# A change to a kernel

A Trainium2 kernel in Tile. Each change is traced through the code before it is run; then its result is given, and at the end why.

## The inputs

From the reference program:

~~~python
kernel_name = 'mk_gnn_preln_d2_gnn_r8_32da44'
~~~

The reference program's inputs, by name, type and shape:

~~~text
x: float32 [6250, 64]
src: int32 [200000]
dst: int32 [200000]
edge_attr_64: float32 [200000, 64]
L0_gnn_W: float32 [64, 64]
L0_gnn_b: float32 [64]
L1_gnn_msg_W1: float32 [192, 64]
L1_gnn_msg_b1: float32 [64]
L1_gnn_msg_W2: float32 [64, 64]
L1_gnn_msg_b2: float32 [64]
L1_gnn_upd_W1: float32 [128, 64]
L1_gnn_upd_b1: float32 [64]
L1_gnn_upd_W2: float32 [64, 64]
L1_gnn_upd_b2: float32 [64]
~~~

## The kernel

This version passes the check below. Parts that the changes do not touch are left out, as marked.

~~~python
from contextlib import ExitStack
import concourse.bass as bass
import concourse.tile as tile
from concourse import bass_isa, mybir
from concourse.bass import ds
from concourse.masks import make_identity
from concourse._compat import with_exitstack
F32 = mybir.dt.float32
BF16 = mybir.dt.bfloat16
F16 = mybir.dt.float16
I32 = mybir.dt.int32
I16 = mybir.dt.int16
AF = mybir.ActivationFunctionType
ALU = mybir.AluOpType
AX = mybir.AxisListType
PSUM = bass.MemoryType.PSUM
DRAM = bass.MemoryType.DRAM
DVE = mybir.EngineType.DVE
P = 128
J = 8
CE = P * J
RP, RB, RI = 125, 16, 100
G = 4
GS = 192
NS = 21
SJ = 30
SE = P * SJ
CAP = 128
RW_ = 72
# ... lines 30 to 48 left out
):
    nc = tc.nc
    N, D = x.shape
    (E,) = src.shape
    NQ = N // P
    LAST = N - NQ * P
    Q = NQ + 1
    NP = (Q + 1) * P
    C = -(-E // CE)
    TAIL = E - CE
    DONE = ((C - 1) * CE - TAIL) // J
    assert 0 < LAST < P and E > CE and ((C - 1) * CE - TAIL) % J == 0
    EB = NS * SE
    CD = -(-(E - EB) // CE)
    DDONE = (EB + (CD - 1) * CE - TAIL) // J
    assert EB < TAIL and (EB + (CD - 1) * CE - TAIL) % J == 0
    assert RP * RB * RI == E
    NB = -(-(Q * P // G) // P)
    PW = P // (2 * G)
    KA, KB = Q * G, Q * 2 * G
    EPS = 1e-5
    NG = 7
    STEPS = NG + 2
    groups = [(q, min(4, Q - q)) for q in range(0, Q, 4)]
    def reach(e):
        return e * N // E - 48
# ... lines 75 to 101 left out
    const = ctx.enter_context(tc.tile_pool(name="const", bufs=1))
    dram = ctx.enter_context(tc.tile_pool(name="dram", bufs=1, space=DRAM))
    def edges(v, c0, c1, e0=0):
        return v[e0 + c0 * CE : e0 + c1 * CE].rearrange("(c p j) -> p c j", p=P, j=J)
    def tail(v):
        return v[TAIL:E].rearrange("(p j) -> p j", j=J)
    def blocks(step, end=Q):
        return [(q, min(step, end - q)) for q in range(0, end, step)]
    def bank(psum, bufs=3):
        return psum.tile([P, 512], F32, name="bank", bufs=bufs)
    table0 = dram.tile([Q * P, D], F32, name="table0")
    table1 = dram.tile([Q * P, D], F32, name="table1")
    sorted_ = [dram.tile([CAP * Q + SE, RW_], F32, name=f"sorted{s}") for s in range(NS)]
    KS = 8
    CS = 2 * GS
    bits_d = [dram.tile([4, PW, KS, CS], BF16, name=f"bits{b}") for b in range(NB)]
    keep = tc.tile_pool(name="keep", bufs=1)
    kp = keep.__enter__()
    xs = const.tile([P, Q, D], F32, name="xs")
    x1 = xs
    dis = const.tile([P, Q], F32, name="dis")
    hT = const.tile([D + 1, NP], F32, name="hT")
    srcd = const.tile([P, CD, J], I32, name="srcd")
    sel = const.tile([P, CD, J], F32, name="sel")
    nsel = const.tile([P, CD], F32, name="nsel")
    ends = const.tile([P, 2, CD], F32, name="ends")
    at_i = const.tile([1, NS + CD], I32, name="at_i")
    more_i = const.tile([1, 1], I32, name="more_i")
    h0 = kp.tile([P, Q, D], F32, name="h0")
    key_a = kp.tile([P, NB * P], F32, name="key_a")
    key_b = kp.tile([P, NB * P // 2], F32, name="key_b")
    table = kp.tile([P, PW, P], BF16, name="table")
    hs = kp.tile([P, Q, 3, D], BF16, name="hs")
    bad_i = kp.tile([1, 1], I32, name="bad_i")
    flag = kp.tile([P, NS + 1], F32, name="flag")
    bits = kp.tile([P, NS, SJ, 2], I32, name="bits")
    hib = kp.tile([P, NS, SJ], BF16, name="hib")
    zero = kp.tile([P, 7 * RW_], F32, name="zero")
    upper_b = kp.tile([P, P], BF16, name="upper_b")
    top = kp.tile([P, P], F32, name="top")
    want = kp.tile([P, NS + CD], F32, name="want")
    more = kp.tile([P, 10], F32, name="more")
    def clear(s, b):
        if s < NS:
            nc.sync.dma_start(
                sorted_[s][: CAP * Q].rearrange("(r b h) d -> r b (h d)", b=Q // 7, h=7)[:, b],
                zero[:CAP])
    def set_dis(pool, pdeg):
        deg = pool.tile([P, Q], F32, name="deg1")
        nc.vector.tensor_scalar(deg, pdeg, 1.0, None, op0=ALU.add)
        nc.scalar.activation(deg, deg, AF.Sqrt)
        nc.vector.reciprocal(dis, deg)
    def gs_block(psum, gs, q, n):
        ph = psum.tile([P, 8, D], F32, name="ph", bufs=2)
        for i in range(n):
            nc.tensor.matmul(ph[:, i, :], hT[:D, (q + i) * P : (q + i + 1) * P], w0_sb,
                             start=True, stop=True)
        nc.vector.tensor_tensor(gs[:, q : q + n, :], ph[:, :n, :],
                                dis[:, q : q + n, None].to_broadcast([P, n, D]), ALU.mult)
    with tc.tile_pool(name="pre", bufs=1) as pre, \
         tc.tile_pool(name="pre_ps", bufs=2, space=PSUM) as psum, \
         tc.manual_schedule(engines={mybir.EngineType.PE, DVE, mybir.EngineType.Activation,
                                     mybir.EngineType.SP, mybir.EngineType.Pool}):
        def few(n):
            return psum.tile([P, 512], F32, name="few")[:, :n]
        runs = pre.tile([P, RB, RI], I32, name="runs")
        dstr = runs[:RP]
        nc.sync.dma_start(dstr, dst.rearrange("(p b i) -> p b i", b=RB, i=RI))
        dstb = pre.tile([P, NS, SJ], I32, name="dstb")
        srcb = pre.tile([P, NS, SJ], I32, name="srcb")
# ... lines 172 to 178 left out
        w0_sb = const.tile([D, D], F32, name="w0_sb")
        nc.sync.dma_start(w0_sb, w0)
        b0_sb = const.tile([P, D], F32, name="b0_sb")
        nc.sync.dma_start(b0_sb, b0[None, :].to_broadcast([P, D]))
        w1a = const.tile([D, D], F32, name="w1a")
        nc.sync.dma_start(w1a, mw1[:D])
        def with_bias(name, w, b):
            t = const.tile([D + 1, D], F32, name=name)
            nc.sync.dma_start(t[:D], w)
            nc.sync.dma_start(t[D : D + 1], b[None, :])
            return t
# ... lines 190 to 192 left out
        w1e = const.tile([P, 2 * D], F32, name="w1e")
# ... lines 194 to 196 left out
        u1 = const.tile([D, 2, D], F32, name="u1")
        nc.sync.dma_start(u1, uw1.rearrange("(h p) d -> p h d", p=D))
        ub1_sb = const.tile([D, 1], F32, name="ub1_sb")
        nc.sync.dma_start(ub1_sb, ub1[:, None])
        ident = const.tile([P, P], F32, name="ident")
        make_identity(nc, ident)
        iota = const.tile([P, P], F32, name="iota")
        nc.gpsimd.iota(iota, pattern=[[1, P]], base=0, channel_multiplier=0,
                       allow_small_or_imprecise_dtypes=True)
        ti = pre.tile([P, 4], I32, name="ti")
        nc.gpsimd.iota(ti[:, :1], pattern=[[0, 1]], base=0, channel_multiplier=1)
        num = pre.tile([P, P], I32, name="num")
        nc.gpsimd.iota(num, pattern=[[1, P]], base=0, channel_multiplier=0)
        first_i = pre.tile([P, 1], I32, name="first_i")
        nc.gpsimd.iota(first_i, pattern=[[0, 1]], base=0, channel_multiplier=G)
        gb_i = pre.tile([P, NB], I32, name="gb_i")
        nc.gpsimd.iota(gb_i, pattern=[[G * P, NB]], base=-1, channel_multiplier=G)
        iota_k = const.tile([P, KB], F16, name="iota_k")
        nc.gpsimd.iota(iota_k, pattern=[[1, KB]], base=1, channel_multiplier=0,
                       allow_small_or_imprecise_dtypes=True)
        nc.gpsimd.memset(zero, 0.0)
        ones_b = pre.tile([P, P], BF16, name="ones_b")
# ... lines 219 to 224 left out
        most = pre.tile([P, NS], F32, name="most")
# ... lines 226 to 229 left out
        for i in range(3):
            t = pre.tile([P, 2, KS, GS], BF16, name=f"lows{i}")
            nc.gpsimd.memset(t[:, :, KS - 1, :], 1.0)
            lows.append(t)
        eps_sb = const.tile([P, 1], F32, name="eps_sb")
        nc.vector.memset(eps_sb, EPS)
        ones = const.tile([P, P], F32, name="ones")
        nc.vector.memset(ones, 1.0)
        nc.vector.memset(more_i, 1)
        excess = pre.tile([P, NB, G + 2], F32, name="excess")
        nc.vector.memset(excess[:, :, G + 1], 0.0)
        less = pre.tile([P, G + 1], F32, name="less")
        for k in range(G + 1):
            nc.vector.memset(less[:, k : k + 1], -float(k))
        upper = pre.tile([P, P], F32, name="upper")
# ... lines 245 to 248 left out
        iota_h = const.tile([P, P], BF16, name="iota_h")
        nc.vector.tensor_copy(iota_h, iota)
        ident_h = pre.tile([P, P], F16, name="ident_h")
        nc.vector.tensor_copy(ident_h, ident)
        ident_b = const.tile([P, P], BF16, name="ident_b")
        nc.vector.tensor_copy(ident_b, ident)
        low = pre.tile([P, P], BF16, name="low")
        low_i = pre.tile([P, P], I32, name="low_i")
# ... lines 257 to 261 left out
        tf = pre.tile([P, 4], F32, name="tf")
        nc.vector.tensor_copy(tf[:, :3], ti[:, 1:4])
        quarter = pre.tile([P, 4], F32, name="quarter")
        nc.vector.tensor_scalar(quarter, iota[:, :4], tf[:, 2:3], None, op0=ALU.is_equal)
        gbase = pre.tile([P, NB], F32, name="gbase")
        nc.vector.tensor_copy(gbase, gb_i)
        odd_i = pre.tile([P, 2], I32, name="odd_i")
        nc.vector.tensor_scalar(odd_i[:, :1], first_i, G, None, op0=ALU.bitwise_and)
        nc.vector.tensor_scalar(odd_i[:, 1:], first_i, P - 1, None, op0=ALU.bitwise_and)
        odd = pre.tile([P, 2], F32, name="odd")
        nc.vector.tensor_copy(odd, odd_i)
        QB = 4 * NB
        fi = pre.tile([RP, 2, RB], I32, name="fi")
# ... lines 275 to 277 left out
        ff = pre.tile([RP, 2, RB], BF16, name="ff")
        nc.vector.tensor_copy(ff, fi)
        under = pre.tile([RP, RB, P], BF16, name="under")
        at_q = pre.tile([RP, RB, QB], BF16, name="at_q")
        over_q = pre.tile([RP, RB, QB], BF16, name="over_q")
# ... lines 283 to 292 left out
        c1 = pre.tile([P, NB, 4], F32, name="c1")
        nc.vector.tensor_tensor(c1, pc1.rearrange("p (b j) -> p b j", j=4),
                                quarter[:, None, :].to_broadcast([P, NB, 4]), ALU.mult)
        at_run = pre.tile([P, NB], F32, name="at_run")
# ... lines 297 to 299 left out
        at_run_i = pre.tile([P, NB], I32, name="at_run_i")
# ... lines 301 to 305 left out
        fewer = pre.tile([P, NB], F32, name="fewer")
        gstart = pre.tile([P, NB], I32, name="gstart")
        gsrc = pre.tile([P, NB, GS], I32, name="gsrc")
        gdst = pre.tile([P, NB, GS], I32, name="gdst")
        def begin(b0_, n):
            s = slice(b0_, b0_ + n)
            lt = pre.tile([P, 3, RI], F32, name="lt")
            nc.vector.tensor_tensor(lt[:, :n], runs[:, s],
                                    gbase[:, s, None].to_broadcast([P, n, RI]), ALU.is_le)
            nc.vector.tensor_reduce(fewer[:, s], lt[:, :n], AX.X, ALU.add)
            nc.vector.tensor_add(fewer[:, s], fewer[:, s], at_run[:, s])
            nc.vector.tensor_scalar(gstart[:, s], fewer[:, s], float(E - GS), None, op0=ALU.min)
        begins = blocks(3, NB)
        nbit = pre.tile([P, KS, P], I32, name="nbit")
# ... lines 320 to 327 left out
        own = pre.tile([P, 2, P], F32, name="own")
# ... lines 329 to 337 left out
        pair = pre.tile([P, PW], F32, name="pair")
# ... lines 339 to 342 left out
        mean = pre.tile([P, Q], F32, name="mean")
# ... lines 344 to 348 left out
        xc = pre.tile([P, Q, D], F32, name="xc")
# ... lines 350 to 359 left out
        def offsets(b0_, n):
            s = slice(b0_, b0_ + n)
            d4 = d4s[b0_] = gdst.bitcast(F32)[:, s]
            nc.vector.tensor_tensor(d4, gdst[:, s], gbase[:, s, None].to_broadcast([P, n, GS]),
                                    ALU.subtract)
            nc.vector.tensor_scalar(d4, d4, 0.0, float(G + 1), op0=ALU.max, op1=ALU.min)
        def sums(b0_, n):
            for j in range(n):
                for k in range(G + 1):
                    over = pre.tile([P, GS], BF16, name="over", bufs=2)
                    nc.scalar.activation(over, d4s[b0_][:, j], AF.Relu, bias=less[:, k : k + 1],
                                         accum_out=excess[:, b0_ + j, k : k + 1])
# ... lines 372 to 378 left out
        var = pre.tile([P, Q], F32, name="var")
        nc.vector.tensor_reduce(var, h0, AX.X, ALU.add)
        std = pre.tile([P, Q], F32, name="std")
# ... lines 382 to 384 left out
        rstd = pre.tile([P, Q], F32, name="rstd")
# ... lines 386 to 393 left out
        def feature_major(q, n):
            pt = bank(psum, 2)[:D].rearrange("d (q p) -> d q p", q=4)
            for j in range(n):
                nc.tensor.transpose(pt[:, j, :], h0[:, q + j, :], ident)
            nc.scalar.copy(hT[:D, q * P : (q + n) * P],
                           pt[:, :n, :].rearrange("d q p -> d (q p)"))
        def keys(b0_, n):
            s = slice(b0_, b0_ + n)
            d4 = d4s[b0_]
            lo16 = pre.tile([P, 2, GS], I16, name="lo16")
# ... lines 404 to 415 left out
            far = pre.tile([P, 2, GS], F16, name="far")
            nc.vector.scalar_tensor_tensor(far[:, :n], d4, -float(G + 1), d4, op0=ALU.add, op1=ALU.mult)
            hi = pre.tile([P, 2, GS], I32, name="hi")
            nc.vector.tensor_scalar(hi[:, :n], gsrc[:, s], 7, None, op0=ALU.arith_shift_right)
            ka = pre.tile([P, 2, P], F32, name="ka")
            nc.vector.scalar_tensor_tensor(ka[:, :n], hi[:, :n, :P], float(G), d4[:, :, :P],
                                           op0=ALU.mult, op1=ALU.add)
            kb = pre.tile([P, 2, GS - P], F32, name="kb")
# ... lines 424 to 426 left out
            kt = pre.tile([P, 2, 2, P], F16, name="kt", bufs=2)
# ... lines 428 to 433 left out
            for i, to in enumerate((key_a, key_b)):
                pk = psum.tile([P, 2, P], F16, name="pk")
# ... lines 436 to 457 left out
        pick = pre.tile([P, G, P], F32, name="pick")
        place = pre.tile([P, G], F32, name="place")
# ... lines 460 to 463 left out
        cnt = pre.tile([P, G, NB], F32, name="cnt")
        first = pre.tile([P, NB, G + 1], F32, name="first")
        nc.vector.tensor_sub(first, excess[:, :, : G + 1], excess[:, :, 1:])
        nc.vector.tensor_sub(cnt.rearrange("p k b -> p b k"), first[:, :, :G], first[:, :, 1:])
        spread = pre.tile([P, G, NB, 4], F32, name="spread")
# ... lines 469 to 474 left out
        miss = pre.tile([P, 1], F32, name="miss")
# ... lines 476 to 496 left out
        lead = pre.tile([P, NS], F32, name="lead")
# ... lines 498 to 500 left out
        base = pre.tile([P, NS], F32, name="base")
# ... lines 502 to 516 left out
        w2u = const.tile([D + 1, D], F32, name="w2u")
        pw = few(D + 1)[:D]
        nc.tensor.transpose(pw, w2, ident[: D + 1, : D + 1])
        w2t = pre.tile([D, D + 1], F32, name="w2t")
# ... lines 521 to 524 left out
    def node_steps(pool, psum, t, q0, n):
# ... lines 526 to 535 left out
        h = pool.tile([P, 7, D], F32, name="h1")[:, :n]
        mean = pool.tile([P, 7], F32, name="mean")[:, :n]
        nc.vector.tensor_reduce(mean, v, AX.X, ALU.add)
        nc.vector.tensor_scalar(mean, mean, 1.0 / D, None, op0=ALU.mult)
        xc = pool.tile([P, 7, D], F32, name="xc")[:, :n]
# ... lines 541 to 544 left out
        var = pool.tile([P, 7], F32, name="var")[:, :n]
        nc.vector.tensor_reduce(var, h, AX.X, ALU.add)
        yield "act"
        std = pool.tile([P, 7], F32, name="std")[:, :n]
        nc.scalar.activation(std, var, AF.Sqrt, bias=eps_sb, scale=1.0 / D)
        yield "dve"
        rstd = pool.tile([P, 7], F32, name="rstd")[:, :n]
# ... lines 552 to 568 left out
        a = pool.tile([P, 7, D], F32, name="a1")[:, :n]
        nc.scalar.copy(a, pn)
        nc.sync.dma_start(table1[q0 * P : (q0 + n) * P, :].rearrange("(q p) d -> p q d", p=P), a)
    class General:
        def __init__(self, pool):
            self.dsti = pool.tile([P, C, J], I32, name="dsti", bufs=1)
            self.srci = pool.tile([P, C, J], I32, name="srci", bufs=1)
# ... lines 576 to 579 left out
            self.dstf = pool.tile([P, C, J], F32, name="dstf", bufs=1)
            self.rel = pool.tile([P, C, J], F32, name="rel", bufs=1)
            self.at = pool.tile([P, C], F32, name="at", bufs=1)
            self.at_i = pool.tile([1, C], I32, name="at_ig", bufs=1)
            with tc.tile_pool(name="gw", bufs=1) as win:
                nc.vector.tensor_copy(self.dstf, self.dsti)
                least = win.tile([P, C], F32, name="least")
                most = win.tile([P, C], F32, name="most")
                nc.vector.tensor_reduce(least, self.dstf, AX.X, ALU.min, negate=True)
                nc.vector.tensor_reduce(most, self.dstf, AX.X, ALU.max)
                nleast = win.tile([P, C], F32, name="nleast")
                amost = win.tile([P, C], F32, name="amost")
# ... lines 592 to 594 left out
                span = win.tile([P, C], F32, name="span")
                nc.vector.tensor_add(span, amost, nleast)
                widest = win.tile([1, 1], I32, name="widest")
                nc.vector.tensor_reduce(widest, span[:1], AX.X, ALU.max)
                quot = win.tile([1, 1], I32, name="quot")
                nc.vector.tensor_scalar(quot, widest, 7, None, op0=ALU.arith_shift_right)
                passes_sb = pool.tile([1, 1], I32, name="passes_sb", bufs=1)
# ... lines 602 to 607 left out
        def windows(self):
            nc.vector.tensor_tensor(self.rel, self.dstf,
                                    self.at[:, :, None].to_broadcast([P, C, J]), ALU.subtract)
            nc.vector.tensor_scalar(self.at_i, self.at[:1], float(NP - P), 0.0, op0=ALU.min,
                                    op1=ALU.max)
        def next_windows(self):
            nc.vector.tensor_scalar(self.at, self.at, float(P), None, op0=ALU.add)
    def window_of(at_i, c):
        return nc.values_load(at_i[0:1, c : c + 1], engines=[DVE], min_val=0, max_val=NP - P,
                              skip_runtime_bounds_check_because="it is clamped to this range")
    def one_hot(pool, c, rel):
        m = pool.tile([P, J, P], F32, name="m", bufs=3)
        for j in range(J):
            nc.vector.tensor_scalar(m[:, j, :], iota, rel[:, c, j : j + 1], None, op0=ALU.is_equal)
        return m
    def gather(pool, c, srci, table, bufs=4):
        g = pool.tile([P, J, D], F32, name="g", bufs=bufs)
        for j in range(J):
            nc.gpsimd.indirect_dma_start(
                out=g[:, j, :], out_offset=None, in_=table[:, :],
                in_offset=bass.IndirectOffsetOnAxis(ap=srci[:, c, j : j + 1], axis=0))
        return g
    def section_events(pool, psum, at, pace, placed, run):
        qs = pool.tile([P, Q, SJ], BF16, name="qs", bufs=1)
        nc.vector.tensor_copy(qs, iota_h[:, :Q, None].to_broadcast([P, Q, SJ]))
        words = run.bitcast(I32)
        nc.vector.memset(words, 0x3F803F80)
        for q in range(7):
            at_ = q * (SJ + 1)
            nc.vector.memset(words[:, at_ // 2 : at_ // 2 + 1], 0x3F80 if at_ % 2 else 0x3F800000)
        run = run.bitcast(BF16)[:, : 7 * (SJ + 1)]
        shift = pool.tile([P, 7], I32, name="shift", bufs=1)
        nc.gpsimd.iota(shift, pattern=[[1, 7]], base=0, channel_multiplier=0)
        spare = pool.tile([P, SJ], F32, name="spare", bufs=1)
        nc.gpsimd.iota(spare, pattern=[[P, SJ]], base=CAP * Q, channel_multiplier=1,
                       allow_small_or_imprecise_dtypes=True)
        class Section:
            def __init__(self, s):
                self.s = s
                self.done = []
                self.edges = {}
            def mark(self):
                self.has = pool.tile([P, Q, SJ + 1], BF16, name="has", bufs=1)
                nc.vector.tensor_tensor(self.has[:, :, 1:],
                                        hib[:, self.s, None, :].to_broadcast([P, Q, SJ]), qs,
                                        ALU.is_equal)
            def before(self):
                self.pr = bank(psum)[:, :Q]
                for j in range(SJ):
                    nc.tensor.matmul(self.pr, upper_b, self.has[:, :, 1 + j], start=(j == 0),
                                     stop=(j == SJ - 1))
            def carry(self):
                nc.scalar.copy(self.has[:, :, 0], self.pr)
            def scan(self, i):
                if i == 0:
                    self.upto = pool.tile([P, Q, SJ + 1], BF16, name="upto", bufs=1)
                for q in range(28 * i, (28, Q)[i], 7):
                    upto, has = (t[:, q : q + 7].rearrange("p q j -> p (q j)")
                                 for t in (self.upto, self.has))
                    nc.vector.tensor_tensor_scan(upto, run, has, 0.0, op0=ALU.mult, op1=ALU.add)
            def own(self):
                nc.vector.tensor_mul(self.upto[:, :, 1:], self.upto[:, :, 1:], self.has[:, :, 1:])
            def add_up(self, i):
                if i == 0:
                    self.place = pool.tile([P, SJ], F32, name="place")
                h = SJ // 2
                nc.vector.tensor_reduce(
                    self.place[:, i * h : (i + 1) * h],
                    self.upto[:, :, 1 + i * h : 1 + (i + 1) * h].rearrange("p q j -> p j q"), AX.X,
                    ALU.add)
            def target(self):
                s, place = self.s, self.place
                nc.vector.tensor_reduce(flag[:, s : s + 1], place, AX.X, ALU.max)
                nc.vector.scalar_tensor_tensor(place, place, float(Q), hib[:, s], op0=ALU.mult,
                                               op1=ALU.add)
                self.to = pool.tile([P, SJ], I32, name="to", bufs=3)
                nc.vector.scalar_tensor_tensor(self.to, place, float(-Q), spare, op0=ALU.add,
                                               op1=ALU.min)
            def codes(self):
                s = self.s
                self.rows = pool.tile([P, SJ, RW_], F32, name="rows", bufs=2)
                bit = self.bit = pool.tile([P, SJ * 2, 7], I32, name="bit", bufs=1)
                nc.vector.tensor_tensor(
                    bit, bits[:, s].rearrange("p j t -> p (j t)")[:, :, None].to_broadcast([P, SJ * 2, 7]),
                    shift[:, None, :].to_broadcast([P, SJ * 2, 7]), ALU.arith_shift_right)
                nc.vector.tensor_scalar(bit, bit, 1, None, op0=ALU.bitwise_and)
            def signs(self):
                s, bit = self.s, self.bit
                nc.vector.tensor_scalar(self.rows.bitcast(BF16)[:, :, 2 * D + 2 :],
                                        bit.rearrange("p (j t) k -> p j (t k)", t=2),
                                        2.0, -1.0, op0=ALU.mult, op1=ALU.add)
                nc.vector.tensor_scalar(self.rows[:, :, D], bits[:, s, :, 1], 1.0, None, op0=ALU.add)
            def load(self, j0, n):
                own = edge_attr[self.s * SE : (self.s + 1) * SE].rearrange("(p j) d -> p j d", j=SJ)
                ea = pool.tile([P, J, D], F32, name="ea", bufs=3)
                nc.sync.dma_start(ea[:, :n], own[:, j0 : j0 + n])
                self.edges[j0] = ea
            def turn(self, j0, n):
                ea = self.edges[j0]
                self.pe = bank(psum).rearrange("p (k e) -> p k e", k=4)
                for k in range(n // 2):
                    nc.tensor.transpose(
                        self.pe[:, k, :],
                        ea[:, 2 * k : 2 * k + 2, :].rearrange("p j d -> p (j d)"), ident)
            def turned(self, j0, n):
                self.eT = pool.tile([P, 4, P], F32, name="eT")
                nc.scalar.copy(self.eT[:, : n // 2], self.pe[:, : n // 2])
            def term(self, j0, n):
                self.py = bank(psum).rearrange("p (j d) -> p j d", j=J)
                for k in range(n // 2):
                    nc.tensor.matmul(self.py[:, 2 * k : 2 * k + 2, :].rearrange("p j d -> p (j d)"),
                                     self.eT[:, k, :], w1e, start=True, stop=True)
            def put(self, j0, n):
                nc.scalar.copy(self.rows[:, j0 : j0 + n, :D], self.py[:, :n])
                for j in range(j0, j0 + n):
                    put = nc.gpsimd.indirect_dma_start(
                        out=sorted_[self.s][:, :], in_=self.rows[:, j, :], in_offset=None,
                        out_offset=bass.IndirectOffsetOnAxis(ap=self.to[:, j : j + 1], axis=0)).ins
                    for other in self.done:
                        tc.declare_no_dep(put, other, reason="their rows are distinct")
                    self.done.append(put)
                placed.extend(self.done[-n:])
        for s in range(NS):
            o = Section(s)
            n0 = s * pace
            at(int(n0) + 0.5 if s else 0, "dve", o.mark)
            at(n0 + 1 if s else 0, "pe", o.before)
            at(n0 + 2 if s else 1, "act", o.carry)
            for i, f in enumerate((lambda o=o: o.scan(0), lambda o=o: o.scan(1), o.own,
                                   lambda o=o: o.add_up(0), lambda o=o: o.add_up(1), o.target,
                                   o.codes, o.signs)):
                at(int(n0) + (7 + i) / 2 if s else 1, "dve", f)
            for b in range(Q // 7):
                at(n0 + b, "sp", lambda s=s, b=b: clear(s + 2, b))
            for j0, n in blocks(J, SJ):
                m = n0 + (5 if s else 0) + j0 * pace / SJ
                for d, engine, f in ((-4, "sp", o.load), (0, "pe", o.turn), (1, "act", o.turned),
                                     (2 if s else 1, "pe", o.term), (3 if s else 2, "act", o.put)):
                    at(max(0, m + d), engine, lambda f=f, j0=j0, n=n: f(j0, n))
    is_bad = nc.values_load(bad_i[0:1, 0:1], min_val=0, max_val=1,
                            skip_runtime_bounds_check_because="it is the result of a comparison")
    with tc.If(is_bad < 1) as branch:
        with tc.tile_pool(name="cw", bufs=2) as cw, tc.tile_pool(name="cn", bufs=1) as cn, \
             tc.tile_pool(name="c_ps", bufs=2, space=PSUM) as psum:
            NW = 7
            six = cw.tile([P, 1], F32, name="six", bufs=1)
            nc.vector.memset(six, -6.0)
            small = psum.tile([P, 512], F32, name="small", bufs=1)
            QP = 4
            NQD = PW // QP
            def low_bits(n, e, ol):
                w, q = divmod(n, NQD)
                pl = bank(psum)
                nc.tensor.matmul(pl, cbs[w][:, e * P : (e + 1) * P],
                                 table[:, q * QP : (q + 1) * QP, :].rearrange("p i n -> p (i n)"),
                                 start=True, stop=True)
                nc.scalar.activation(ol[:, e].rearrange("p i n -> p (i n)"), pl, AF.Relu, bias=six)
            def count(n, i, a, ol):
                w, q = divmod(n, NQD)
                pc = psum.tile([P, 2, 512], F32, name="pc")
                for u in range(2):
                    pr = w * PW + q * QP + i + u
                    for e in range(3):
                        key, col, m, name = ((key_a, 2 * pr + e, KA, "cka") if e < 2 else
                                             (key_b, pr, KB, "ckb"))
                        ok = cw.tile([P, m], BF16, name=name, bufs=16 if e < 2 else 8)
# ... lines 774 to 779 left out
                        nc.tensor.matmul(to, ol[:, e, i + u, :], ok, start=(e == 0), stop=(e == 2),
                                         skip_group_check=True)
                c = (q * QP + i) * 2 * G
                def out_(copy):
                    copy(a[:, :, c : c + 4 * G].rearrange("p h (u t) -> p u h t", u=2),
                         pc[:, :, :KB].rearrange("p u (h t) -> p u h t", t=2 * G))
                out_(nc.scalar.copy)
            def apply(w, part):
                pg = small[:, w % 2 * 3 * D : (w % 2 + 1) * 3 * D]
                if part == 0:
                    nc.tensor.matmul(pg, ident_b, hs[:, w].rearrange("p k d -> p (k d)"),
                                     start=True, stop=False, skip_group_check=True)
                for h in range(part * Q // NQD, (part + 1) * Q // NQD):
                    nc.tensor.matmul(pg, as_[w][:, h, :], hs[:, h].rearrange("p k d -> p (k d)"),
                                     start=False, stop=(h == Q - 1), skip_group_check=True)
# ... lines 795 to 797 left out
            def reduce(w):
                q0, n = [g for g in node_groups if g[0] <= w][-1]
                if w == q0:
                    aggs[q0] = cn.tile([P, NW, D], F32, name="agg")
                pg = small[:, w % 2 * 3 * D : (w % 2 + 1) * 3 * D]
                nc.vector.tensor_reduce(aggs[q0][:, w - q0, :],
                                        pg.rearrange("p (k d) -> p d k", k=3), AX.X, ALU.add)
                if w == q0 + n - 1:
                    run_nodes(node_steps(cn, psum, aggs[q0][:, :n], q0, n))
            def run_nodes(steps):
                engine = next(steps, None)
                if engine is not None:
                    at(here[0] + (2 if engine == "dve" else 1), engine, lambda: run_nodes(steps))
            def chunk_events(n0):
                dstd = cn.tile([P, CD, J], I32, name="dstd")
                off = dstd.bitcast(F32)
                lead = cn.tile([P, CD], F32, name="lead")
                part = -(-CD // 4)
                pb = []
                def load():
                    nc.sync.dma_start(dstd[:, : CD - 1, :], edges(dst, 0, CD - 1, EB))
                    nc.sync.dma_start(dstd[:, CD - 1, :], tail(dst))
                def least():
                    pb.append(bank(psum)[:, :CD])
                    nc.tensor.matmul(pb[0], top, lead, start=True, stop=True)
                def base():
                    nc.vector.tensor_copy(lead, pb[0])
                    nc.vector.tensor_scalar(at_i[:, NS:], lead[:1], float(NP - P), 0.0, op0=ALU.min,
                                            op1=ALU.max)
                    nc.vector.tensor_tensor(want[:, NS:], lead, want[:, NS:], ALU.is_lt)
                def third(i):
                    s = slice(i * part, min(CD, (i + 1) * part))
                    n = s.stop - s.start
                    t = cn.tile([P, part, J], BF16, name="third")[:, :n]
                    nc.vector.tensor_tensor(t, off[:, s], off[:, s, J - 1 : J].to_broadcast([P, n, J]),
                                            ALU.not_equal)
                    nc.vector.tensor_mul(t, t, sel[:, s])
                    nc.vector.tensor_reduce(more[:, 4 + i : 5 + i], t.rearrange("p c j -> p (c j)"), AX.X,
                                            ALU.max)
                def last():
                    for i in range(2):
                        nc.vector.tensor_copy(ends[:, i], off[:, :, i * (J - 1)])
                    nc.vector.memset(ends[:DDONE, :, CD - 1], -1.0)
                    nc.vector.tensor_reduce(more[:, 8:9], want, AX.X, ALU.max)
                def all_():
                    nc.vector.tensor_scalar(more[:, :2], more[:, :2], float(P), None, op0=ALU.is_ge)
                    nc.vector.tensor_scalar(more[:, 2:4], more[:, 2:4], 0.0, None, op0=ALU.is_lt)
                    nc.vector.tensor_reduce(flag[:, NS:], more, AX.X, ALU.max)
                flat = off.rearrange("p c j -> p (c j)")
                at(n0, "sp", load)
                at(n0 + 12, "dve", lambda: nc.vector.tensor_copy(lead, dstd[:, :, 0]))
                at(n0 + 12, "pe", least)
                at(n0 + 14, "dve", base)
                for i, f in enumerate((
                        lambda: nc.vector.tensor_tensor(
                            off, dstd, lead[:, :, None].to_broadcast([P, CD, J]), ALU.subtract),
                        lambda: nc.vector.tensor_tensor(
                            sel, off, off[:, :, 0:1].to_broadcast([P, CD, J]), ALU.not_equal),
                        *[lambda i=i: third(i) for i in range(4)],
                        lambda: nc.vector.tensor_reduce(more[:, 0:1], flat, AX.X, ALU.max),
                        lambda: nc.vector.tensor_reduce(more[:, 2:3], flat, AX.X, ALU.min),
                        lambda: nc.vector.tensor_reduce(nsel, sel, AX.X, ALU.add),
                        last, all_)):
                    at(n0 + 16 + 2 * i, "dve", f)
            here, events = [0], {}
            def at(n, engine, f):
                n = int(2 * n) / 2 if engine == "dve" else int(n)
                events.setdefault((n, engine), []).append(f)
            def do(engine, half=0):
                for f in events.pop((here[0] + half, engine), []):
                    f()
            assert Q % NW == 0
            NQUADS = Q * NQD
            put, cbs, as_, ols = [], {}, {}, {}
            def load_bits(w):
                cbs[w] = cw.tile([P, CS], BF16, name="cb", bufs=3)
                nc.sync.dma_start(cbs[w], bits_d[w // 4][w % 4].rearrange("i k s -> (i k) s"))
            def new_low_bits(n):
                ols[n] = cw.tile([P, 3, QP, P], BF16, name="cl", bufs=3)
            with tc.manual_schedule(engines={mybir.EngineType.PE, DVE, mybir.EngineType.Activation,
                                             mybir.EngineType.SP}):
                section_events(cw, psum, at, (NQUADS - 8) / NS, put,
                               small[:, 6 * D : 6 * D + 7 * (SJ + 1) // 2 + 1])
# ... lines 881 to 885 left out
                while here[0] < NQUADS + 1 or events:
# ... lines 887 to 896 left out
                    if n < NQUADS:
                        if q == 0:
                            as_[w] = cw.tile([P, Q, P], BF16, name="a")
# ... lines 900 to 914 left out
            seen = cw.tile([P, J, D], F32, name="ea", bufs=3).rearrange("p j d -> p (j d)")
            fence = nc.sync.dma_start(seen[:1, :RW_], sorted_[NS - 1][:1, :]).ins
            for i in put:
                tc.add_manual_dep(
# ... lines 919 to 921 left out
            over = cn.tile([P, NS + 1], F32, name="over")
            nc.vector.tensor_scalar(over[:, :NS], flag[:, :NS], float(CAP), None, op0=ALU.is_gt)
            nc.vector.tensor_copy(over[:, NS:], flag[:, NS:])
            some = cn.tile([P, 2], F32, name="some")
# ... lines 926 to 928 left out
    with branch.Else():
        with tc.tile_pool(name="gen", bufs=1) as gen:
            all_ = General(gen)
            dsti = all_.dsti
            acc = gen.tile([D, NP], F32, name="acc0")
            nc.gpsimd.memset(acc, 0.0)
            with tc.tile_pool(name="gen_oh", bufs=3) as oh, \
                 tc.tile_pool(name="gen_ps", bufs=2, space=PSUM) as psum:
                ti = oh.tile([P, C, J], I32, name="ti", bufs=1)
                hi = oh.tile([P, C, J], F32, name="hi", bufs=1)
                lo = oh.tile([P, C, J], F32, name="lo", bufs=1)
# ... lines 940 to 943 left out
                pdeg = psum.tile([P, Q], F32, name="pdeg", bufs=1)
                for c in range(C):
                    ol = oh.tile([P, J, P], BF16, name="ol")
                    oq = oh.tile([P, J, Q], BF16, name="oq")
# ... lines 948 to 956 left out
                gs = gen.tile([P, Q, D], F32, name="gs")
# ... lines 958 to 962 left out
            with tc.tile_pool(name="e0", bufs=1) as pool, \
                 tc.tile_pool(name="e0_ps", bufs=3, space=PSUM) as psum:
                with tc.For_i(0, all_.passes, 1):
                    all_.windows()
                    for c in range(C):
# ... lines 968 to 970 left out
                        pa = psum.tile([D, P], F32, name="pa")
# ... lines 972 to 976 left out
            with tc.tile_pool(name="mid", bufs=2) as mid, \
                 tc.tile_pool(name="mid_ps", bufs=2, space=PSUM) as psum:
                for q, n in blocks(7):
                    pm = psum.tile([P, 7, D], F32, name="pm")
# ... lines 981 to 983 left out
                    sums = mid.tile([P, 7, D], F32, name="sums")[:, :n]
# ... lines 985 to 988 left out
    late = ctx.enter_context(tc.tile_pool(name="late", bufs=1))
    acc = late.tile([D + 1, NP], F32, name="acc")
    def end_groups(pool, slot):
        uts = []
        for i in range(2):
            t = pool.tile([D + 1, 4 * P], F32, name=f"ut{i}", bufs=1)
            nc.gpsimd.memset(t[D : D + 1, :], 1.0)
            uts.append(t)
        for q, n in groups:
# ... lines 998 to 1007 left out
            o = pool.tile([P, 4, D], F32, name="o")
# ... lines 1009 to 1018 left out
    with tc.If(is_more < 1) as rows:
        with tc.tile_pool(name="r1", bufs=2) as pool, \
             tc.tile_pool(name="r1_ps", bufs=1, space=PSUM) as psum:
            NSUM = 3
            sums = []
            for i in range(NSUM):
                t = pool.tile([P, 2, D + 1], F32, name=f"sums{i}", bufs=1)
                nc.gpsimd.memset(t[:, 0, D : D + 1], float(J))
                sums.append(t)
            def slot():
                return psum.tile([P, 512], F32, name="pl", bufs=2)
            def chunk_rows(c):
                e0 = min(EB + c * CE, TAIL)
                return edge_attr[e0 : e0 + CE].rearrange("(p j) d -> p j d", j=J)
            def front(c):
                ea = pool.tile([P, J, D], F32, name="ea", bufs=3)
# ... lines 1035 to 1037 left out
                hw = pool.tile([D + 1, P], F32, name="hw")
                nc.vector.tensor_copy(hw, hT[:, ds(w, P)])
                m = pool.tile([P, 2, P], F32, name="m", bufs=3)
# ... lines 1041 to 1044 left out
                pe = psum.tile([P, J // 2, P], F32, name="pe")
# ... lines 1046 to 1049 left out
                eT = pool.tile([P, J // 2, P], F32, name="eT")
                nc.scalar.copy(eT, pe)
                mix = psum.tile([P, 512], F32, name="mix")
# ... lines 1053 to 1057 left out
                mT = pool.tile([P, 2, P], F32, name="mT")
                nc.scalar.copy(mT, pm)
                nc.tensor.matmul(pb, hw, w1b, start=True, stop=True)
                bw = pool.tile([P, D], F32, name="bw")
                nc.scalar.copy(bw, pb)
                pp = psum.tile([P, J, D], F32, name="pp")
# ... lines 1064 to 1068 left out
                z = pool.tile([P, J, D], F32, name="z")
# ... lines 1070 to 1074 left out
                h = pool.tile([P, 2, J, D], F32, name="h")
# ... lines 1076 to 1084 left out
            def back(s, m, w):
                pa = slot()[: D + 1, :P]
                for i in range(2):
                    nc.tensor.matmul(pa, s[:, i, :], m[:, i, :], start=(i == 0), stop=(i == 1))
                nc.vector.tensor_add(acc[:, ds(w, P)], acc[:, ds(w, P)], pa)
            def chunks():
                pending = None
                for c in range(CD):
                    this = front(c)
                    if pending is not None:
                        back(*pending)
                    pending = this
                    yield
                back(*pending)
                yield
            ts = pool.tile([P, Q, 3, D], BF16, name="ts", bufs=1)
            def in_terms(to, v, rest):
                nc.scalar.copy(to[0], v)
                nc.vector.tensor_sub(rest, v, to[0])
                nc.scalar.copy(to[1], rest)
                nc.vector.tensor_sub(to[2], rest, to[1])
            def split_table():
                for q, n in blocks(7):
                    v = pool.tile([P, NG, P], F32, name="ms")[:, :, :D]
                    nc.sync.dma_start(
                        v[:, :n], table1[q * P : (q + n) * P, :].rearrange("(q p) d -> p q d", p=P))
                    rest = pool.tile([P, NG, D], F32, name="zs")
                    in_terms([ts[:, q : q + n, i] for i in range(3)], v, rest)
            NT = 14 * NG
            code = pool.tile([NT, 14, P], BF16, name="code", bufs=1)
            def set_code():
                with tc.tile_pool(name="cd", bufs=1) as cd:
                    r = cd.tile([NT, 3], I32, name="r")
# ... lines 1118 to 1123 left out
                    which = cd.tile([NT, 1], F32, name="which")
                    nc.vector.tensor_copy(which, r[:, 1:2])
                    n = cd.tile([NT, P], I32, name="n")
# ... lines 1127 to 1132 left out
                    mine = cd.tile([NT, 14], F32, name="mine")
# ... lines 1134 to 1136 left out
            six = pool.tile([P, 1], F32, name="six", bufs=1)
            nc.vector.memset(six, -6.0)
            iota_1 = pool.tile([P, P], F32, name="iota_1", bufs=1)
            nc.vector.tensor_scalar(iota_1, iota, 1.0, None, op0=ALU.add)
            NH = 3
            hid = []
            for i in range(NH):
                t = pool.tile([P, NG, D + 1], F32, name=f"hid{i}", bufs=1)
                nc.gpsimd.memset(t[:, :, D : D + 1], 1.0)
                hid.append(t)
            def load(s, es, b):
                nc.sync.dma_start(
                    es[:, 7 * b : 7 * b + 7, :].rearrange("r h d -> r (h d)"),
                    sorted_[s][: CAP * Q].rearrange("(r b h) d -> r b (h d)", b=Q // 7, h=7)[:, b])
            def sections():
                after = pool.tile([CAP, Q, RW_], F32, name="es")
                for b in range(Q // 7):
                    load(0, after, b)
                for s in range(NS):
                    es = after
                    w = window_of(at_i, s)
                    hw = pool.tile([D + 1, P], F32, name="hw")
                    nc.vector.tensor_copy(hw, hT[:, ds(w, P)])
                    duo = psum.tile([P, 2048], mybir.dt.uint8, name="duo")
                    pc = duo[:NT, : 2 * NG * CAP].bitcast(BF16).rearrange("p (g e) -> p g e", g=NG)
                    pa = duo[:, 2048 - 4 * (D + 1) :].bitcast(F32)
                    cv = pool.tile([CAP, Q, 14], BF16, name="cv", bufs=1)
# ... lines 1164 to 1169 left out
                    ct = pool.tile([NT, NG, CAP], BF16, name="ct")
# ... lines 1171 to 1173 left out
                    bs = pool.tile([P, 3, D], BF16, name="bs")
                    rest = pool.tile([P, D], F32, name="br")
                    in_terms([bs[:, i] for i in range(3)], pb, rest)
                    yield
                    if s + 1 < NS:
                        after = pool.tile([CAP, Q, RW_], F32, name="es")
                    for k in range(NG):
                        if s + 1 < NS:
                            load(s + 1, after, k)
                        oh = pool.tile([P, 2, NG, CAP], BF16, name="oh")
# ... lines 1184 to 1192 left out
                        z = pool.tile([P, NG, D], F32, name="zs")
                        for g0, n in blocks(4, NG):
                            pz = psum.tile([P, 4, 2, D], F32, name="pz", bufs=2)
# ... lines 1196 to 1209 left out
                        m = pool.tile([P, NG, P], F32, name="ms")
# ... lines 1211 to 1220 left out
                    sa = pool.tile([P, D + 1], F32, name="sa")
# ... lines 1222 to 1234 left out
    with rows.Else():
        def edge_rows(c):
            e0 = min(c * CE, TAIL)
            return edge_attr[e0 : e0 + CE].rearrange("(p j) d -> p j d", j=J)
        with tc.tile_pool(name="e1", bufs=2) as pool, \
             tc.tile_pool(name="e1_ps", bufs=1, space=PSUM) as psum:
            NH = 3
            hid = []
            nc.gpsimd.memset(acc, 0.0)
            for i in range(NH):
                t = pool.tile([P, J, D + 1], F32, name=f"hid{i}", bufs=1)
# ... lines 1246 to 1248 left out
            def front(c):
                ea = pool.tile([P, J, D], F32, name="ea", bufs=4)
# ... lines 1251 to 1254 left out
                hw = pool.tile([D + 1, P], F32, name="hw")
                nc.vector.tensor_copy(hw, hT[:, ds(w, P)])
                pe = psum.tile([P, J // 2, P], F32, name="pe")
# ... lines 1258 to 1260 left out
                eT = pool.tile([P, J // 2, P], F32, name="eT")
                nc.scalar.copy(eT, pe)
                mT = pool.tile([P, J, P], F32, name="mT")
                for k in range(2):
                    pm = psum.tile([P, 4, P], F32, name="pm", bufs=2)
# ... lines 1266 to 1271 left out
                pb = psum.tile([P, D], F32, name="pb")
                nc.tensor.matmul(pb, hw, w1b, start=True, stop=True)
                bw = pool.tile([P, D], F32, name="bw")
                nc.scalar.copy(bw, pb)
                pp = psum.tile([P, J, D], F32, name="pp", bufs=2)
# ... lines 1277 to 1283 left out
                z = pool.tile([P, J, D], F32, name="z")
# ... lines 1285 to 1288 left out
            def back(h, m, w):
                pa = psum.tile([D + 1, P], F32, name="pa", bufs=2)
                for j in range(J):
                    nc.tensor.matmul(pa, h[:, j, :], m[:, j, :], start=(j == 0), stop=(j == J - 1))
                nc.vector.tensor_add(acc[:, ds(w, P)], acc[:, ds(w, P)], pa)
# ... lines 1294 to 1302 left out
        with tc.tile_pool(name="end", bufs=2) as pool, \
             tc.tile_pool(name="end_ps", bufs=4, space=PSUM) as psum:
            for _ in end_groups(pool, lambda: psum.tile([P, 512], F32, name="pl")):
                pass
_INS = ['x', 'src', 'dst', 'edge_attr_64', 'L0_gnn_W', 'L0_gnn_b', 'L1_gnn_msg_W1', 'L1_gnn_msg_b1',
        'L1_gnn_msg_W2', 'L1_gnn_msg_b2', 'L1_gnn_upd_W1', 'L1_gnn_upd_b1', 'L1_gnn_upd_W2',
        'L1_gnn_upd_b2']
_OUTS = [((6250, 64), 'float32')]
def kernel(**inputs):
# ... lines 1312 to 1318 left out
    for name in _INS:
        a = _np.ascontiguousarray(inputs[name])
        arrays[f"in_{name}_dram"] = a
        args.append(nc.dram_tensor(f"in_{name}_dram", a.shape, _mybir.dt.from_np(a.dtype), kind="ExternalInput").ap())
    for i, (shape, dtype) in enumerate(_OUTS):
        dt = _mybir.dt.from_np(_np.dtype(dtype))
        args.append(nc.dram_tensor(f"out_{i}_dram", shape, dt, kind="ExternalOutput").ap())
# ... lines 1326 to 1331 left out
~~~

## The check

Each version is built for the chip and then run in the instruction-level simulator with its race detector on. The run must end, and the outputs must be finite and agree with the reference within bounds. A version can fail by a data race, a semaphore race, a deadlock, NaN or inf, wrong values, a read of memory that it has not written, or a refusal by the build. The simulator fills memory that was never written with NaN and refuses most reads of bytes that still belong to an earlier tile. Tile gives a tile its slot at its first write; tiles of one tag take their slots in the order in which the code first writes them, while other ready work may be reordered; a deadlock over slots is found when the kernel is built.

## Change 1, to the kernel above

~~~diff
--- before.py
+++ after.py
@@ -627,15 +627,12 @@
                 out=g[:, j, :], out_offset=None, in_=table[:, :],
                 in_offset=bass.IndirectOffsetOnAxis(ap=srci[:, c, j : j + 1], axis=0))
         return g
-    def section_events(pool, psum, at, pace, placed, run):
-        qs = pool.tile([P, Q, SJ], BF16, name="qs", bufs=1)
-        nc.vector.tensor_copy(qs, iota_h[:, :Q, None].to_broadcast([P, Q, SJ]))
-        words = run.bitcast(I32)
-        nc.vector.memset(words, 0x3F803F80)
-        for q in range(7):
-            at_ = q * (SJ + 1)
-            nc.vector.memset(words[:, at_ // 2 : at_ // 2 + 1], 0x3F80 if at_ % 2 else 0x3F800000)
-        run = run.bitcast(BF16)[:, : 7 * (SJ + 1)]
+    def section_events(pool, psum, at, pace, placed):
+        tri = pool.tile([P, SJ, SJ], BF16, name="tri", bufs=1)
+        apart = pool.tile([P, SJ, RW_], F32, name="rows", bufs=2)[:, :, :SJ]
+        nc.gpsimd.iota(apart, pattern=[[1, SJ], [-1, SJ]], base=0, channel_multiplier=0,
+                       allow_small_or_imprecise_dtypes=True)
+        nc.vector.tensor_scalar(tri, apart, 0.0, None, op0=ALU.is_ge)
         shift = pool.tile([P, 7], I32, name="shift", bufs=1)
         nc.gpsimd.iota(shift, pattern=[[1, 7]], base=0, channel_multiplier=0)
         spare = pool.tile([P, SJ], F32, name="spare", bufs=1)
@@ -647,34 +644,32 @@
                 self.done = []
                 self.edges = {}
             def mark(self):
-                self.has = pool.tile([P, Q, SJ + 1], BF16, name="has", bufs=1)
-                nc.vector.tensor_tensor(self.has[:, :, 1:],
-                                        hib[:, self.s, None, :].to_broadcast([P, Q, SJ]), qs,
-                                        ALU.is_equal)
+                self.has = pool.tile([P, SJ, Q], BF16, name="has", bufs=1)
+                nc.vector.tensor_tensor(self.has, hib[:, self.s, :, None].to_broadcast([P, SJ, Q]),
+                                        iota_h[:, None, :Q].to_broadcast([P, SJ, Q]), ALU.is_equal)
+            def own(self):
+                self.ahead = pool.tile([P, SJ, Q + SJ], BF16, name="ahead", bufs=1)
+                mine = self.ahead[:, :, Q:]
+                h = hib[:, self.s]
+                nc.vector.tensor_tensor(mine, h[:, :, None].to_broadcast([P, SJ, SJ]),
+                                        h[:, None, :].to_broadcast([P, SJ, SJ]), ALU.is_equal)
+                nc.vector.tensor_mul(mine, mine, tri)
             def before(self):
                 self.pr = bank(psum)[:, :Q]
                 for j in range(SJ):
-                    nc.tensor.matmul(self.pr, upper_b, self.has[:, :, 1 + j], start=(j == 0),
+                    nc.tensor.matmul(self.pr, upper_b, self.has[:, j], start=(j == 0),
                                      stop=(j == SJ - 1))
             def carry(self):
-                nc.scalar.copy(self.has[:, :, 0], self.pr)
-            def scan(self, i):
-                if i == 0:
-                    self.upto = pool.tile([P, Q, SJ + 1], BF16, name="upto", bufs=1)
-                for q in range(28 * i, (28, Q)[i], 7):
-                    upto, has = (t[:, q : q + 7].rearrange("p q j -> p (q j)")
-                                 for t in (self.upto, self.has))
-                    nc.vector.tensor_tensor_scan(upto, run, has, 0.0, op0=ALU.mult, op1=ALU.add)
-            def own(self):
-                nc.vector.tensor_mul(self.upto[:, :, 1:], self.upto[:, :, 1:], self.has[:, :, 1:])
+                self.lower = pool.tile([P, Q], BF16, name="lower", bufs=1)
+                nc.scalar.copy(self.lower, self.pr)
+            def others(self):
+                nc.vector.tensor_mul(self.ahead[:, :, :Q], self.has,
+                                     self.lower[:, None, :].to_broadcast([P, SJ, Q]))
             def add_up(self, i):
                 if i == 0:
                     self.place = pool.tile([P, SJ], F32, name="place")
-                h = SJ // 2
-                nc.vector.tensor_reduce(
-                    self.place[:, i * h : (i + 1) * h],
-                    self.upto[:, :, 1 + i * h : 1 + (i + 1) * h].rearrange("p q j -> p j q"), AX.X,
-                    ALU.add)
+                h = slice(i * SJ // 2, (i + 1) * SJ // 2)
+                nc.vector.tensor_reduce(self.place[:, h], self.ahead[:, h], AX.X, ALU.add)
             def target(self):
                 s, place = self.s, self.place
                 nc.vector.tensor_reduce(flag[:, s : s + 1], place, AX.X, ALU.max)
@@ -733,14 +728,14 @@
             at(int(n0) + 0.5 if s else 0, "dve", o.mark)
             at(n0 + 1 if s else 0, "pe", o.before)
             at(n0 + 2 if s else 1, "act", o.carry)
-            for i, f in enumerate((lambda o=o: o.scan(0), lambda o=o: o.scan(1), o.own,
-                                   lambda o=o: o.add_up(0), lambda o=o: o.add_up(1), o.target,
-                                   o.codes, o.signs)):
+            at(int(n0) + 1 if s else 0, "dve", o.own)
+            for i, f in enumerate((o.others, lambda o=o: o.add_up(0), lambda o=o: o.add_up(1),
+                                   o.target, o.codes, o.signs)):
                 at(int(n0) + (7 + i) / 2 if s else 1, "dve", f)
             for b in range(Q // 7):
                 at(n0 + b, "sp", lambda s=s, b=b: clear(s + 2, b))
             for j0, n in blocks(J, SJ):
-                m = n0 + (5 if s else 0) + j0 * pace / SJ
+                m = n0 + (4 if s else 0) + j0 * pace / SJ
                 for d, engine, f in ((-4, "sp", o.load), (0, "pe", o.turn), (1, "act", o.turned),
                                      (2 if s else 1, "pe", o.term), (3 if s else 2, "act", o.put)):
                     at(max(0, m + d), engine, lambda f=f, j0=j0, n=n: f(j0, n))
@@ -876,8 +871,7 @@
                 ols[n] = cw.tile([P, 3, QP, P], BF16, name="cl", bufs=3)
             with tc.manual_schedule(engines={mybir.EngineType.PE, DVE, mybir.EngineType.Activation,
                                              mybir.EngineType.SP}):
-                section_events(cw, psum, at, (NQUADS - 8) / NS, put,
-                               small[:, 6 * D : 6 * D + 7 * (SJ + 1) // 2 + 1])
+                section_events(cw, psum, at, (NQUADS - 7) / NS, put)
                 chunk_events(24)
                 load_bits(0)
                 new_low_bits(0)
~~~

### Trace

**Step 1. Hunks in diff order.**
- `section_events` loses `run`. `qs`, the `words` memsets and the `run` view go. New are `tri` [128,30,30] BF16 (bufs=1) and `apart`, a slice of a tile with tag `rows` (bufs=2), filled by a GpSimd iota.
- `mark`: `has` becomes [128,30,49].
- `own`: moved earlier; writes `ahead[:, :, Q:]`, a tile of [128,30,79].
- `before`: reads `self.has[:, j]`. `carry`: writes the new tile `lower` [128,49].
- `scan` goes, `others` is new, and `add_up` reduces `ahead`.
- Events: `own` at `int(n0) + 1`; the DVE chain is two entries shorter; m uses 4, not 5.
- The call site passes pace `(NQUADS - 7) / NS` and no slice of `small`.

**Step 2. Constants.** N=6250 gives Q=49, and P=128 gives PW=16, NQD=4, NQUADS=196. The pace is 189/21 = 9.0, so n0 = 0, 9, 18, ..., 180.

**Step 3. `tri`.** The pattern `[[1, SJ], [-1, SJ]]` gives j−k. For j=0 the row is 0, −1, ..., −29; for j=29 it is 29, ..., 0. `is_ge 0.0` gives 1 for k ≤ j. The output slice `[:, :, :SJ]` is F32 [128,30,30] with row step 72, inside the tile. It is in SBUF, so GpSimd may write it. The values are small integers, exact in F32. The DVE read follows as a tracked dependency.

**Step 4. Does `apart` upset the `rows` ring?** First writes are in the order `apart`, rows of s=0, rows of s=1. Rows of s=1 take the slot of `apart`, whose last reader is the `tensor_scalar` that makes `tri`, issued before every event. Slot size stays 30·72·4 = 8640 B. Rows of s=0 are fully written before the scatter: columns 0..63 by `put`, 64 by `signs`, and BF16 elements 130..143 (columns 65..71) by `signs`. No leftover of `apart` is relied on.

**Step 5. The arithmetic.** The old code placed the carry in column 0 of each q, scanned inclusively along j, masked by `has`, and summed over q: lower count for j's own q plus the inclusive count of equal q up to j. New: `others` gives `has[j,q] * lower[q]`, whose sum is `lower[q_j]`. `mine[j,k]` is (h[j]==h[k])·(k≤j), whose sum is that inclusive count. For j=0 the second sum is 1; for j=29 it counts all matches. The total is the same and still starts at 1, so `float(-Q)` in `target` still fits. BF16 holds `lower` exactly to 256, and it was BF16 before. Above CAP=128 `flag` trips either way.

**Step 6. Shapes.** `hib[:, s, :, None]` and `iota_h[:, None, :Q]` both broadcast to [128,30,49]. `h[:, None, :]` and `h[:, :, None]` broadcast to [128,30,30]. `add_up` slices are 0:15 and 15:30. The reduce runs over 79 columns into F32 `place`, so the accumulation output is not low precision. All 79 columns are written: 0..48 by `others`, 49..78 by `own`. `before` passes a contiguous [128,49] moving operand to one PSUM bank, with start at j=0 and stop at j=29.

**Step 7. Is `lower` emitted before `others` reads it?** For s=1, n0=9: `mark` 9.5, `own` 10, `before` 10, `carry` 11, `others` 12.5, `add_up` 13 and 13.5, `target` 14, `codes` 14.5, `signs` 15. For s=0, `mark` and `own` are at 0, and `carry` (ACT) and `others` (DVE) are both at 1. Order inside a step lies in the omitted loop. The former `scan(0)` at 1 read `has[:, :, 0]`, written by `carry` at the same step 1, so this pair needs exactly the order that the old values needed. The same argument covers `mark` and `before` at 0.

**Step 8. Single-buffer tiles.** `ahead` of s=1 is first written at 10, and s=0's last reader ran at 1. In general the last reader is at n0+4.5 and the next write at n0+10. `has` is last read at n0+3.5 and rewritten at n0+9.5. `lower` is read at n0+3.5 and rewritten at n0+11. Every release stands earlier in its queue, so there is no cycle.

**Step 9. The shift of m.** For s≥1, m = n0+4, 6.4, 8.8, 11.2. The first `put` is at n0+7, after `signs` at n0+6 and `target` at n0+5. The last is at n0+14, with the next section's `signs` at n0+15, and two `rows` slots hold that. `ea` has three slots: a load three blocks later comes at least 2 steps after the freeing `turn`. For s=0, loads fall at 0,0,0,3 and turns at 0,2,4,7; the fourth load follows the first turn. For s=20, n0=180, the last `put` falls at 194, inside the loop.

**Step 10. Can the three `bank` slots now lock?** Section offsets modulo 9: turns 4,6,8,2; terms 6,8,1,4; `before` 1. At most two per step, each read by ACT a step later. The long holder is `pb`: `least` at 36, `base` at 38. Step 37 adds s=3's term and s=4's `before`: three holders, all slots. At step 38 ACT frees two, from PE work already issued. The old timetable put a turn (36.6), a term (36.2), `before` (36.8) and `least` all at 36, which is denser. The new pattern asks for less than that loop demonstrably carried. Banks inside `node_steps` are partly unseen.

**Step 11. Bank `small`.** The DVE-written columns 384 onward vanish together with their only reader, `tensor_tensor_scan`. `apply` writes columns 0..383 and `reduce` reads them, unchanged.

**Step 12. Space.** With 32 B rounding, the old three tiles take 2944+3040+3040 = 9024 B. The new four take 1824+2944+4768+128 = 9664 B, a growth of 640 B. Printed tiles, with three assumed bias matrices: const 53632, keep 55328, `cw` 89376, `cn` about 12128, together about 210464 B against about 208 KiB. About 2.4 KB remains, less whatever omitted `node_steps` tiles take. The printed lines do not show an overflow, but a slim residual risk stays.

**Step 13. Weighing.** No printed line yields a race, an unwritten read or a changed value. The riskiest new access is `others` reading `lower` in section 0, closed by `at(n0 + 2 if s else 1, "act", o.carry)` keeping the slot that the old scan depended on. Next is the 640 B of space. The forecast is a pass, with a build refusal for space as the main alternative.

Verdict before the run: it passes the check (chance of passing: 85 in 100).

### Result

The version passed the check. It also gave the right result on a Trainium2 chip.

## Why change 1 passed

A near version failed with a data race:

~~~text
PsumBankConflict: PSUM bank conflict (core 0): PE WRITE(small_1169) and the earlier DVE READ(small_1169) both use PSUM bank 0, partitions 0-31, and nothing orders them: the earlier instruction is DVE instruction #436 and engine PE is only synchronized with DVE instructions through #420.
[cut]
~~~

From that version to this one (the hunks that bear on the fault; one other is left out):

~~~diff
--- before.py
+++ after.py
@@ -628,13 +628,10 @@
                 in_offset=bass.IndirectOffsetOnAxis(ap=srci[:, c, j : j + 1], axis=0))
         return g
-    def section_events(pool, psum, at, pace, placed, run, scans, sums):
-        qs = pool.tile([P, Q, SJ], BF16, name="qs", bufs=1)
-        nc.vector.tensor_copy(qs, iota_h[:, :Q, None].to_broadcast([P, Q, SJ]))
-        words = run.bitcast(I32)
-        nc.vector.memset(words, 0x3F803F80)
-        for q in range(7):
-            at_ = q * (SJ + 1)
-            nc.vector.memset(words[:, at_ // 2 : at_ // 2 + 1], 0x3F80 if at_ % 2 else 0x3F800000)
-        run = run.bitcast(BF16)[:, : 7 * (SJ + 1)]
+    def section_events(pool, psum, at, pace, placed):
+        tri = pool.tile([P, SJ, SJ], BF16, name="tri", bufs=1)
+        apart = pool.tile([P, SJ, RW_], F32, name="rows", bufs=2)[:, :, :SJ]
+        nc.gpsimd.iota(apart, pattern=[[1, SJ], [-1, SJ]], base=0, channel_multiplier=0,
+                       allow_small_or_imprecise_dtypes=True)
+        nc.vector.tensor_scalar(tri, apart, 0.0, None, op0=ALU.is_ge)
         shift = pool.tile([P, 7], I32, name="shift", bufs=1)
         nc.gpsimd.iota(shift, pattern=[[1, 7]], base=0, channel_multiplier=0)
@@ -648,36 +645,30 @@
                 self.edges = {}
             def mark(self):
-                self.has = pool.tile([P, Q, SJ + 1], BF16, name="has", bufs=1)
-                nc.vector.tensor_tensor(self.has[:, :, 1:],
-                                        hib[:, self.s, None, :].to_broadcast([P, Q, SJ]), qs,
-                                        ALU.is_equal)
+                self.has = pool.tile([P, SJ, Q], BF16, name="has", bufs=1)
+                nc.vector.tensor_tensor(self.has, hib[:, self.s, :, None].to_broadcast([P, SJ, Q]),
+                                        iota_h[:, None, :Q].to_broadcast([P, SJ, Q]), ALU.is_equal)
+            def own(self):
+                self.ahead = pool.tile([P, SJ, Q + SJ], BF16, name="ahead", bufs=1)
+                mine = self.ahead[:, :, Q:]
+                h = hib[:, self.s]
+                nc.vector.tensor_tensor(mine, h[:, :, None].to_broadcast([P, SJ, SJ]),
+                                        h[:, None, :].to_broadcast([P, SJ, SJ]), ALU.is_equal)
+                nc.vector.tensor_mul(mine, mine, tri)
             def before(self):
                 self.pr = bank(psum)[:, :Q]
                 for j in range(SJ):
-                    nc.tensor.matmul(self.pr, upper_b, self.has[:, :, 1 + j], start=(j == 0),
+                    nc.tensor.matmul(self.pr, upper_b, self.has[:, j], start=(j == 0),
                                      stop=(j == SJ - 1))
             def carry(self):
-                nc.scalar.copy(self.has[:, :, 0], self.pr)
-            def scan(self, i):
-                if i == 0:
-                    self.upto = pool.tile([P, Q, SJ + 1], BF16, name="upto", bufs=1)
-                for q in range(28 * i, (28, Q)[i], 7):
-                    upto, has = (t[:, q : q + 7].rearrange("p q j -> p (q j)")
-                                 for t in (self.upto, self.has))
-                    scan = nc.vector.tensor_tensor_scan(upto, run, has, 0.0, op0=ALU.mult,
-                                                        op1=ALU.add).ins
-                    for other in sums[-80:]:
-                        tc.declare_no_dep(scan, other, reason="the flags lie behind the sums")
-                    scans.append(scan)
-            def own(self):
-                nc.vector.tensor_mul(self.upto[:, :, 1:], self.upto[:, :, 1:], self.has[:, :, 1:])
+                self.lower = pool.tile([P, Q], BF16, name="lower", bufs=1)
+                nc.scalar.copy(self.lower, self.pr)
+            def others(self):
+                nc.vector.tensor_mul(self.ahead[:, :, :Q], self.has,
+                                     self.lower[:, None, :].to_broadcast([P, SJ, Q]))
             def add_up(self, i):
                 if i == 0:
                     self.place = pool.tile([P, SJ], F32, name="place")
-                h = SJ // 2
-                nc.vector.tensor_reduce(
-                    self.place[:, i * h : (i + 1) * h],
-                    self.upto[:, :, 1 + i * h : 1 + (i + 1) * h].rearrange("p q j -> p j q"), AX.X,
-                    ALU.add)
+                h = slice(i * SJ // 2, (i + 1) * SJ // 2)
+                nc.vector.tensor_reduce(self.place[:, h], self.ahead[:, h], AX.X, ALU.add)
             def target(self):
                 s, place = self.s, self.place
@@ -789,16 +780,12 @@
                          pc[:, :, :KB].rearrange("p u (h t) -> p u h t", t=2 * G))
                 out_(nc.scalar.copy)
-            def summed(product):
-                for scan in scans[-21:]:
-                    tc.declare_no_dep(product.ins, scan, reason="the flags lie behind the sums")
-                sums_of.append(product.ins)
             def apply(w, part):
                 pg = small[:, w % 2 * 3 * D : (w % 2 + 1) * 3 * D]
                 if part == 0:
-                    summed(nc.tensor.matmul(pg, ident_b, hs[:, w].rearrange("p k d -> p (k d)"),
-                                            start=True, stop=False, skip_group_check=True))
+                    nc.tensor.matmul(pg, ident_b, hs[:, w].rearrange("p k d -> p (k d)"),
+                                     start=True, stop=False, skip_group_check=True)
                 for h in range(part * Q // NQD, (part + 1) * Q // NQD):
-                    summed(nc.tensor.matmul(pg, as_[w][:, h, :], hs[:, h].rearrange("p k d -> p (k d)"),
-                                            start=False, stop=(h == Q - 1), skip_group_check=True))
+                    nc.tensor.matmul(pg, as_[w][:, h, :], hs[:, h].rearrange("p k d -> p (k d)"),
+                                     start=False, stop=(h == Q - 1), skip_group_check=True)
             node_groups = blocks(NW, 42) + [(42, 4), (46, 3)]
             assert sum(node_groups[-1]) == Q
@@ -878,5 +865,4 @@
             NQUADS = Q * NQD
             put, cbs, as_, ols = [], {}, {}, {}
-            scans, sums_of = [], []
             def load_bits(w):
                 cbs[w] = cw.tile([P, CS], BF16, name="cb", bufs=3)
@@ -886,6 +872,5 @@
             with tc.manual_schedule(engines={mybir.EngineType.PE, DVE, mybir.EngineType.Activation,
                                              mybir.EngineType.SP}):
-                section_events(cw, psum, at, (NQUADS - 8) / NS, put,
-                               small[:, 6 * D : 6 * D + 7 * (SJ + 1) // 2 + 1], scans, sums_of)
+                section_events(cw, psum, at, (NQUADS - 7) / NS, put)
                 chunk_events(24)
                 load_bits(0)
~~~

The delicate place is the PSUM tile `small`. `apply` writes its sum columns with PE and `reduce` reads them with DVE. In the near version DVE also read the flags behind them, as the `run` operand of `tensor_tensor_scan`, and `tc.declare_no_dep(scan, other, reason="the flags lie behind the sums")` and its twin in `summed` removed the ordering against the matmuls. The columns are disjoint, but the bank is one.

The message reports this: PE WRITE(small_1169) and DVE READ(small_1169) on bank 0, partitions 0-31, with PE synchronized with DVE only through #420 while the read is #436. The read is likely a scan; the message does not name the opcode.

The deciding rule is the Trainium skill's PSUM page: two engines on the same bank × quadrant collide whichever bytes they touch.

This version counts with `mine`, `tri` and `self.ahead`, all in SBUF, and calls `section_events(cw, psum, at, (NQUADS - 7) / NS, put)` without a slice of `small`. The DVE accesses of `small` left in the printed lines are the `tensor_reduce` reads in `reduce`, with no waiver, so Tile's tracking orders them. The kernel before the change also read flags in `small`, but its printed lines carried no waiver on accesses of `small` (the one in `put` concerns only the scatters into `sorted_`), so Tile's tracking protected it there.

The values hold because `lower[q_j]` plus the matches with k ≤ j equals the old scanned count.

The trace in hindsight. The forecast was right. Steps 5 and 11 decide it: the same count, and no flags left in `small`. Step 11 does not state that disjoint columns still share a bank.

Step 10 is false in "three holders, all slots": `low_bits` also takes `pl = bank(psum)`, once per `e` of three, so the count leaves out a printed user of the ring. Its call places are left out. The build passing settles the slot doubt.

Step 7 rested on the left-out event loop. Step 12 rested on assumed bias matrices and unseen `node_steps` tiles; its 640 B growth recounts correctly. The pass settles that space sufficed and that `lower` is ready in time. The chip result was right too.

To carry over. When a change moves data into or out of a PSUM tile that another engine writes, check ordering by bank and quadrant rather than by column, and treat a `declare_no_dep` between two engines that is justified only by disjoint columns of one bank and quadrant as a fault, unless something else orders the two accesses.
